# A change to a kernel

A Trainium2 kernel in raw Bass. Each change is traced through the code before it is run; then its result is given, and at the end why.

## The inputs

From the reference program:

~~~python
kernel_name = 'mk_adj_ffn_d2_adj_r2_13e86f'
~~~

The reference program's inputs, by name, type and shape:

~~~text
x: float32 [128, 128, 128]
adj: int32 [128, 128]
L0_gnn_W: float32 [128, 128]
L0_gnn_a: float32 [256, 1]
L0_ffn_gamma: float32 [128]
L0_ffn_beta: float32 [128]
L0_ffn_Wr: float32 [128, 8]
L0_ffn_br: float32 [8]
L0_ffn_W1: float32 [8, 128, 256]
L0_ffn_b1: float32 [8, 256]
L0_ffn_W2: float32 [8, 256, 128]
L0_ffn_b2: float32 [8, 128]
L1_gnn_W: float32 [128, 128]
L1_gnn_a: float32 [256, 1]
L1_ffn_router_w: float32 [32, 128]
L1_ffn_router_b: float32 [32]
L1_ffn_W1: float32 [32, 128, 32]
L1_ffn_b1: float32 [32, 32]
L1_ffn_W2: float32 [32, 32, 128]
L1_ffn_b2: float32 [32, 128]
~~~

## The kernel

This version passes the check below. Parts that the changes do not touch are left out, as marked.

~~~python
from contextlib import ExitStack
import concourse.bass as bass
from concourse import mybir
F32 = mybir.dt.float32
F32R = mybir.dt.float32r
BF16 = mybir.dt.bfloat16
I32 = mybir.dt.int32
U32 = mybir.dt.uint32
ALU = mybir.AluOpType
ACT = mybir.ActivationFunctionType
AX = mybir.AxisListType
P = 128
NGRAPH = 128
G = 4
T = G * P
NGROUP = NGRAPH // G
E0, H0 = 8, 256
C0 = H0 // P
E1, H1 = 32, 32
NCH = E1 * H1 // P
SLOTS = 8
assert E0 == SLOTS and NCH == SLOTS
# ... lines 23 to 31 stand in the diff
        self.n = 2 * j + (p - lag)
        self.fixed = isinstance(j, int)
    @property
    def par(self):
        return (self.p - self.lag) % 2
    @property
    def half(self):
        return self.j + (self.p - self.lag) // 2
    def live(self):
        return not self.fixed or 0 <= self.n < NGROUP
    def before(self, k):
        return At(self.j, self.p, self.lag + k)
    def count(self, per, k):
        if not self.fixed:
            return per * self.n + k
        if self.n < 0:
            return None
        return per * NGROUP if self.n >= NGROUP else per * self.n + k
def program(nc, x, adj, W_0, a_0, gamma, beta, Wr, br, W1_0, b1_0, W2_0, b2_0,
            W_1, a_1, rw, rb, W1_1, b1_1, W2_1, b2_1, out):
    ctx = ExitStack()
    with ctx:
        def sb(name, shape, dt=F32):
            return ctx.enter_context(nc.sbuf_tensor(name, shape, dt))
# ... lines 56 to 58 left out
        def sem(name):
            if name not in sems:
                sems[name] = ctx.enter_context(nc.semaphore(name))
            return sems[name]
        def after(eng, name, g, per=1, k=1):
            v = g.count(per, k)
            if v is not None:
                eng.wait_ge(sem(name), v)
# ... lines 67 to 71 left out
        Wg = [sb(f"Wg{l}", [P, P + 1]) for l in range(2)]
# ... lines 73 to 79 left out
        wr_sb = sb("wr_sb", [P, E0])
        brow = sb("brow", [P, E0])
        rw_row = sb("rw_row", [E1, P])
        rwT = sb("rwT", [P, E1])
        rbrow = sb("rbrow", [P, E1])
        iota_i = sb("iota_i", [P, E1], I32)
        iota = sb("iota", [P, E1])
# ... lines 87 to 94 left out
        v1hi = sb("v1hi", [P, E1 * H1], F32R)
        v1lo = sb("v1lo", [P, E1 * H1], F32R)
        v2hi = sb("v2hi", [P, NCH, P], F32R)
        v2lo = sb("v2lo", [P, NCH, P], F32R)
# ... lines 99 to 126 stand in the diff
        top = {k: sb(f"top{k}", [P, G, 8]) for k in "CF"}
        idx = {k: sb(f"idx{k}", [P, G, 8], U32) for k in "CF"}
        idf = {k: sb(f"idf{k}", [P, G, 2]) for k in "CF"}
        dif = sb("dif", [P, G])
        th = sb("th", [P, G])
# ... lines 132 to 136 left out
        wT = [sb(f"wT{p}", [64, T], F32R) for p in range(2)]
        wb = [sb(f"wb{s}", [P, T]) for s in range(2)]
        x1n = sb("x1n", [P, G, P])
        ohc = sb("ohc", [P, G, 3 * E1])
        ohT = [sb(f"ohT{p}", [3 * E1, T], F32R) for p in range(2)]
        with ExitStack() as early:
            def raw(name, shape, dt=F32):
# ... lines 144 to 151 left out
            selraw = raw("selraw", [96, E1 * H1])
            selhi = raw("selhi", [96, E1 * H1], F32R)
            arow = raw("arow", [P, 2, 2, P])
            wprod = raw("wprod", [P, 2, 2, P])
# ... lines 156 to 161 stand in the diff
        rhi = [sb(f"rhi{s}", [P, T], F32R) for s in range(2)]
        rlo = [sb(f"rlo{s}", [P, T], F32R) for s in range(2)]
        ym = [sb(f"ym{s}", [P, T]) for s in range(2)]
# ... lines 165 to 168 left out
        OB = pb("O")
        TP0 = pb("TP0")
        TP1 = pb("TP1")
        HB = pb("H")
        SB = pb("S")
        TPB = dict(A=TP0, B=TP0, C=TP0, E=TP1, F=TP1)
        def g4(t):
            return t[:, :].rearrange("p (g f) -> p g f", g=G)
        def each(body):
            def run(eng, *a):
                for i in range(FIRST):
                    body(i // 2, i % 2)
                with eng.Fori(FIRST // 2, NGROUP // 2) as j:
                    for p in range(2):
                        body(j, p)
# ... lines 184 to 191 stand in the diff
            else:
                after(eng, "d_l2", g.before(1), E0, E0 + s - 1)
# ... lines 194 to 199 left out
        xg = x.rearrange("(n g) t f -> n t g f", g=G)
# ... lines 201 to 203 left out
        def _(sp):
            def const(dst, src):
                sp.dma_start(dst, src).then_inc(sem("const_in"), 16)
# ... lines 207 to 223 left out
                const(c2raw[32 * r:32 * r + 32, :], b2_1)
            const(b2row[:, :], b2_0)
# ... lines 226 to 237 stand in the diff
                    sp.dma_start(og[g.n], fin[g.par][:, :, :]).then_inc(sem(f"stored{g.par}"), 16)
            body(sp)
            for p in range(2):
                sp.wait_ge(sem(f"stored{p}"), 16 * (NGROUP // 2))
        @block.gpsimd
        def _(pool):
# ... lines 244 to 254 left out
            pool.iota(iota_i[:, :], pattern=[[1, E1]], base=0, channel_multiplier=0).then_inc(sem("iota"), 1)
            pool.wait_ge(sem("b1_in"), 32)
            pool.wait_ge(sem("masked"), 1)
            pool.wait_ge(sem("iota"), 1)
# ... lines 259 to 264 left out
            def rstd(k, g):
# ... lines 266 to 269 left out
                if k != "C":
                    after(pool, f"xn{k}", g.before(1))
                    pool.tensor_tensor(rs[k][:, :], ve[k][:, :], neghalf[:, :], ALU.pow).then_inc(sem(f"rstd{k}"), 1)
# ... lines 273 to 281 left out
                pool.tensor_scalar(c[1], c[2], EPS, None, ALU.add).then_inc(sem("second"), 1)
# ... lines 283 to 285 left out
                after(pool, f"xn{k}", g.before(1))
                pool.tensor_tensor(rs[k][:, :], c[0], c[3], ALU.mult).then_inc(sem(f"rstd{k}"), 1)
            @each
# ... lines 289 to 306 stand in the diff
                        if e >= 2:
                            after(pool, "ysum", g, SLOTS - 1, e - 1)
                        to = acc[g.par]
                        pool.tensor_tensor(to[:, :], to[:, :], ym[e % 2][:, :], ALU.add).then_inc(sem("ysum"), 1)
            body(pool)
        @block.scalar
        def _(act):
            def xT_out(k, g):
                after(act, f"xn_ps{k}", g)
                if k in "AE":
                    after(act, f"s_ps{k}", g.before(1))
                    act.activation(xnT[k][:, :], TPB[k][:, :], ACT.Copy).then_inc(sem(f"xnT{k}"), 1)
                    return
                after(act, f"lg_ps{k}", g.before(1))
                after(act, f"xlo{k}", g.before(1))
                user, n = ("d_l1", E0 * C0) if k == "C" else ("m_l1", NCH)
                if k == "C":
                    act.activation(xnT[k][:, :], TPB[k][:, :], ACT.Identity, scale=gcol[:, 0:1], bias=bcol[:, 0:1])
                    after(act, user, g.before(2), n, n)
                    act.activation(xhi[k][g.par][:, :], TPB[k][:, :], ACT.Identity, scale=gcol[:, 0:1],
                                   bias=bcol[:, 0:1]).then_inc(sem(f"xnT{k}"), 1)
                else:
                    act.activation(xnT[k][:, :], TPB[k][:, :], ACT.Copy)
                    after(act, user, g.before(2), n, n)
# ... lines 331 to 344 stand in the diff
                    if g.live():
                        after(act, f"score{src}", g)
                        after(act, f"pr_ps{k}", g.before(1))
                        after(act, f"rsum{k}", g.before(1))
                        act.activation(pr[k][:, :, :], sc[src][:, :, :], ACT.Exp).then_inc(sem(f"pr{k}"), 1)
# ... lines 350 to 357 stand in the diff
                for s in range(SLOTS):
                    g = at["D"]
                    if g.live():
                        for c in range(C0):
# ... lines 362 to 367 left out
                            act.activation(hid[s % 2][c][:, :], ZB[c][:, :], ACT.Gelu,
                                           bias=b1col[:, n:n + 1]).then_inc(sem("gelu"), 1)
# ... lines 370 to 375 stand in the diff
                        else:
                            after(act, "ym", g.before(1), E0, E0 + s - 1)
                        act.activation(wb[s % 2][:, :], ZB[0][:, :], ACT.Copy).then_inc(sem("wb"), 1)
# ... lines 379 to 384 left out
                    if s == 0 and g.live():
                        after(act, "m_l2", g, NCH, NCH)
                        after(act, "out_ps", g.before(1))
# ... lines 388 to 420 stand in the diff
                            after(act, "m_l2", g.before(2), NCH, NCH)
                            act.activation(ohT[g.par][:, :], TP0[0:3 * E1, :], ACT.Copy).then_inc(sem("ohT"), 1)
            body(act)
        @block.vector
        def _(dve):
# ... lines 426 to 459 left out
            dve.wait_ge(sem("iota"), 1)
# ... lines 461 to 471 left out
            dve.tensor_copy(b1col[:, :], TP0[:, E1:E1 + E0 * C0]).then_inc(sem("cols"), 1)
            dve.wait_ge(sem("cols"), 1)
            def stats(k, g, xin):
                for n in range(G):
                    last = dve.bn_stats(st[k][:, n, :], xin[:, n, :])
                last.then_inc(sem(f"stats{k}"), 1)
# ... lines 478 to 480 left out
                for n in range(G):
                    last = dve.bn_aggr(mv[k][:, n, :], st[k][:, n, :])
                last.then_inc(sem(f"moments{k}"), 1)
            def norm(k, g, xin):
                after(dve, f"rstd{k}", g)
                after(dve, f"xn_ps{k}", g.before(1))
                for n in range(G):
# ... lines 488 to 501 stand in the diff
                                         ALU.max).then_inc(sem(f"leaky{k}"), 1)
                after(dve, f"leaky{k}", g)
                dve.reduce_max(em[k][:, :], sc[k][:, :, :], AX.X).then_inc(sem(f"rowmax{k}"), 1)
                after(dve, f"rowmax{k}", g)
                dve.tensor_tensor(sc[k][:, :, :], sc[k][:, :, :], em[k][:, :].unsqueeze(2).broadcast_to([P, G, P]),
                                  ALU.subtract).then_inc(sem(f"score{k}"), 1)
            def row_sums(k, g):
                after(dve, f"pr{k}", g)
                dve.reduce_sum(rsum[k][:, :], pr[k][:, :, :], AX.X).then_inc(sem(f"rsum{k}"), 1)
                after(dve, f"rsum{k}", g)
                after(dve, f"z{k}", g.before(1))
                dve.reciprocal(rinv[k][:, :], rsum[k][:, :]).then_inc(sem(f"rinv{k}"), 1)
            def attended(k, g):
                after(dve, f"rinv{k}", g)
                after(dve, f"att_ps{k}", g)
                if k == "B":
                    after(dve, "x1a", g.before(1))
                dve.tensor_tensor(z[k][:, :, :], g4(HB), rinv[k][:, :].unsqueeze(2).broadcast_to([P, G, P]),
                                  ALU.mult).then_inc(sem(f"z{k}"), 1)
                after(dve, f"z{k}", g)
            def logits(k, g, bias, n):
                after(dve, f"lg_ps{k}", g)
                dve.tensor_tensor(lg[k][:, :, :], SB[:, 0:G * n].rearrange("p (g e) -> p g e", g=G),
                                  bias[:, :].unsqueeze(1).broadcast_to([P, G, n]), ALU.add).then_inc(sem(f"lg{k}"), 1)
                started(dve)
                after(dve, f"lg{k}", g)
                for q in range(G):
                    last = dve.max(top[k][:, q, :], lg[k][:, q, :])
                last.then_inc(sem(f"top{k}"), 1)
                started(dve)
                after(dve, f"top{k}", g)
                for q in range(G):
                    last = dve.max_index(idx[k][:, q, :], top[k][:, q, :], lg[k][:, q, :])
                last.then_inc(sem(f"idx{k}"), 1)
                after(dve, f"idx{k}", g)
                dve.tensor_copy(idf[k][:, :, :], idx[k][:, :, 0:2]).then_inc(sem(f"idf{k}"), 1)
            @each
            def body(j, p):
# ... lines 540 to 564 stand in the diff
                    if g.live():
                        after(dve, "d_l2", g, E0, e + 1)
                        after(dve, "wb", g, E0, e + 1)
                        if e == 0:
                            after(dve, "y_ps", g.before(2))
                            to = acc[g.par]
                        else:
                            to = ym[e % 2]
                            if e >= 3:
                                after(dve, "ysum", g, SLOTS - 1, e - 2)
                            else:
                                after(dve, "ysum", g.before(1), SLOTS - 1, SLOTS - 1 + min(e - 2, 0))
                        dve.scalar_tensor_tensor(to[:, :], YB[:, :], b2col[:, e:e + 1], wb[e % 2][:, :], ALU.add,
                                                 ALU.mult).then_inc(sem("ym"), 1)
                    if M.live():
                        after(dve, "relu", M, NCH, s + 1)
                        m2_done(dve, M, s)
                        dve.scalar_tensor_tensor(rlo[s % 2][:, :], ZB[1][:, :], 0.0,
# ... lines 583 to 608 stand in the diff
                            dve.scalar_tensor_tensor(x3[F.par][:, :, :], z["F"][:, :, :], 0.0, x2[F.par][:, :, :], ALU.max,
                                                     ALU.add).then_inc(sem("x3"), 1)
                            after(dve, "x3", F)
                            stats("F", F, x3[F.par])
                        if E.live():
# ... lines 614 to 639 stand in the diff
                            dve.tensor_tensor(dif[:, :], top["C"][:, :, 0], top["C"][:, :, 1], ALU.subtract).then_inc(sem("dif"), 1)
                            after(dve, "idfC", C)
                            for n in range(2):
# ... lines 643 to 663 stand in the diff
                            dve.tensor_scalar(w01[:, 1, :], th[:, :], -0.5, 0.5, ALU.mult, ALU.add).then_inc(sem("w01"), 1)
# ... lines 665 to 670 left out
                            dve.tensor_tensor(wgt[:, :, :], ohw[:, 0, :, :], ohw[:, 1, :, :], ALU.add).then_inc(sem("wgt"), 1)
                            after(dve, "wgt", C)
                            after(dve, "wT_ps", C.before(1))
                            dve.tensor_copy(wcat[:, :, 0:E0].bitcast(F32R), wgt[:, :, :]).then_inc(sem("whi"), 1)
# ... lines 675 to 684 stand in the diff
            pe.wait_ge(sem("ident"), 1)
            pe.wait_ge(sem("const_in"), 16 * NCONST)
            pe.transpose(TP0[:, 0:E1], rw_row[:, :], ident[0:E1, 0:E1])
# ... lines 688 to 692 left out
            def turn(bank, src, done, n=P):
                for q in range(G):
                    last = pe.transpose(bank[0:n, q * P:(q + 1) * P], src[:, q, :], ident[:, :])
                last.then_inc(sem(done), 1)
# ... lines 697 to 714 stand in the diff
                    last = pe.matmul(HB[:, q * P:(q + 1) * P], prT[k][:, q * P:(q + 1) * P], hg[src][g.par][:, q, 0:P],
                                     start=(q == 0), stop=(q == G - 1), skip_group_check=True)
                last.then_inc(sem(f"att_ps{k}"), 1)
            def route(k, g, w, n):
                after(pe, f"xnT{k}", g)
                for q in range(G):
                    last = pe.matmul(SB[:, q * n:(q + 1) * n], xnT[k][:, q * P:(q + 1) * P], w[:, :],
                                     start=(q == 0), stop=(q == G - 1), skip_group_check=True)
                last.then_inc(sem(f"lg_ps{k}"), 1)
            @each
            def body(j, p):
                at = {k: At(j, p, lag) for k, lag in LAG.items()}
                A, B, C, D, E, F, M, O = (at[k] for k in "ABCDEFMO")
                def split(out_, w_hi, w_lo, k, g, stop, done):
# ... lines 729 to 731 left out
                    last = pe.matmul(out_[:, :], w_hi, lo[:, :], start=False, stop=stop)
# ... lines 733 to 745 left out
                def second_layer(g, e):
# ... lines 747 to 755 left out
                    for c in range(C0):
                        after(pe, f"hlo{c}", g, E0, e + 1)
# ... lines 758 to 776 stand in the diff
                    after(pe, "rlo", g, NCH, c + 1)
                    pe.matmul(OB[:, :], v2hi[:, c, :], rhi[c % 2][:, :], start=(c == 0), stop=False)
                    pe.matmul(OB[:, :], v2lo[:, c, :], rhi[c % 2][:, :], start=False, stop=False)
                    last = pe.matmul(OB[:, :], v2hi[:, c, :], rlo[c % 2][:, :], start=False, stop=False)
                    if c == NCH - 1:
                        last = pe.matmul(OB[:, :], c2[:, :], ohT[g.par][0:2 * E1, :], start=False, stop=True)
                    last.then_inc(sem("m_l2"), 1)
                for s in range(SLOTS):
                    if D.live():
                        if s == 0:
                            after(pe, "xloC", D)
                        for c in range(C0):
# ... lines 789 to 791 left out
                            split(ZB[c], w1hi[:, w], w1lo[:, w], "C", D, True, "d_l1")
# ... lines 793 to 798 stand in the diff
                        z_free(0, s, 1)
                        pe.matmul(ZB[0][:, :], spread[:, s * P:(s + 1) * P], wT[D.par][:, :], start=True,
                                  stop=True).then_inc(sem("wb_ps"), 1)
                    if M.live():
                        if s == 0:
                            after(pe, "xloF", M)
                            after(pe, "ohT", M)
                        z_free(1, s, 1)
                        w = slice(s * P, (s + 1) * P)
# ... lines 808 to 897 stand in the diff
                    if g.live():
# ... lines 899 to 917 left out
~~~

## The check

Each version is built for the chip and then run in the instruction-level simulator with its race detector on. The run must end, and the outputs must be finite and agree with the reference within bounds. A version can fail by a data race, a semaphore race, a deadlock, NaN or inf, wrong values, a read of memory that it has not written, or a refusal by the build. The simulator fills memory that was never written with NaN and refuses most reads of bytes that still belong to an earlier tile.

## Change 1, to the kernel above

~~~diff
--- before.py
+++ after.py
@@ -23,9 +23,9 @@
 EPS = 1e-5
 SLOPE = (0.2, 0.01)
 MASKED = -1e30
-LAG = dict(A=0, B=1, C=2, D=3, E=4, F=5, M=6, O=7)
+LAG = dict(A=0, a=1, B=2, C=3, D=4, E=5, e=6, F=7, M=8, O=9)
 NITER = NGROUP + LAG["O"]
-FIRST = 10
+FIRST = 12
 class At:
     def __init__(self, j, p, lag):
         self.j, self.p, self.lag = j, p, lag
@@ -99,28 +99,28 @@
         c2 = sb("c2", [64, P], F32R)
         sel = sb("sel", [96, E1 * H1], F32R)
         x0 = [sb(f"x0_{p}", [P, G, P]) for p in range(2)]
+        x0k = [sb(f"x0k_{p}", [P, G, P]) for p in range(2)]
         x1 = [sb(f"x1_{p}", [P, G, P]) for p in range(2)]
         x2 = [sb(f"x2_{p}", [P, G, P]) for p in range(2)]
         x3 = [sb(f"x3_{p}", [P, G, P]) for p in range(2)]
-        fin = [sb(f"fin{p}", [P, G, P]) for p in range(2)]
         st = {k: sb(f"st{k}", [P, G, 6]) for k in "ACEF"}
         mv = {k: sb(f"mv{k}", [P, G, 2]) for k in "ACEF"}
         ve = {k: sb(f"ve{k}", [P, G]) for k in "ACEF"}
         rs = {k: sb(f"rs{k}", [P, G]) for k in "ACEF"}
         v2t = sb("v2t", [P, 4, G])
-        xn = {k: sb(f"xn{k}", [P, G, P]) for k in "ACEF"}
+        xn = {k: sb(f"xn{k}", [P, G, P]) for k in "AE"}
+        xn["C"], xn["F"] = xn["A"], xn["E"]
         xnT = {k: sb(f"xnT{k}", [P, T]) for k in "ACEF"}
-        hg = {k: [sb(f"hg{k}{p}", [P, G, P + 1]) for p in range(2)] for k in "AE"}
-        tt = dict.fromkeys("AE", sb("tt", [P, G, P]))
+        hg = {k: [sb(f"hg{k}{p}", [P, G, P]) for p in range(2)] for k in "AE"}
+        s1 = {k: sb(f"s1{k}", [P, G]) for k in "AE"}
+        tt = {k: sb(f"tt{k}", [P, G, P]) for k in "AE"}
         em = {k: sb(f"em{k}", [P, G]) for k in "AE"}
         sc = {k: sb(f"sc{k}", [P, G, P]) for k in "AE"}
         pr = {k: sb(f"pr{k}", [P, G, P]) for k in "BF"}
-        prT = {k: sb(f"prT{k}", [P, T]) for k in "BF"}
         rsum = {k: sb(f"rsum{k}", [P, G]) for k in "BF"}
         rinv = {k: sb(f"rinv{k}", [P, G]) for k in "BF"}
         z = {k: sb(f"z{k}", [P, G, P]) for k in "BF"}
         zneg = sb("zneg", [P, G, P])
-        eneg = sb("eneg", [P, G, P])
         xhi = {k: [sb(f"xhi{k}{p}", [P, T], F32R) for p in range(2)] for k in "CF"}
         xlo = {k: [sb(f"xlo{k}{p}", [P, T], F32R) for p in range(2)] for k in "CF"}
         lg = {"C": sb("lgC", [P, G, E0]), "F": sb("lgF", [P, G, E1])}
@@ -156,6 +156,8 @@
             adj_i = raw("adj_i", [P, P], I32)
             adj_f = raw("adj_f", [P, P])
             adj_m = raw("adj_m", [P, 2, P])
+        prT = {k: sb(f"prT{k}", [P, T]) for k in "BF"}
+        fin = [sb(f"fin{p}", [P, G, P]) for p in range(2)]
         hid = [[sb(f"hid{s}{c}", [P, T]) for c in range(C0)] for s in range(2)]
         hhi = [[sb(f"hhi{s}{c}", [P, T], F32R) for c in range(C0)] for s in range(2)]
         hlo = [[sb(f"hlo{s}{c}", [P, T], F32R) for c in range(C0)] for s in range(2)]
@@ -184,8 +186,11 @@
                 for i in range(NGROUP, NITER):
                     body(i // 2, i % 2)
             return run
-        def h3():
-            return HB[:, 0:(G - 1) * (P + 1)].rearrange("p (g f) -> p g f", g=G - 1)
+        def h3(k):
+            return (HB if k == "A" else TP1)[:, 0:(G - 1) * (P + 1)].rearrange("p (g f) -> p g f", g=G - 1)
+        def h4(k):
+            n = "AE".index(k) * (P + 1)
+            return TP0[:, n:n + P + 1]
         def l2_done(eng, g, s):
             if s >= 2:
                 after(eng, "d_l2", g, E0, s - 1)
@@ -226,12 +231,22 @@
             for r in range(2):
                 sp.dma_start(selraw[32 * r:32 * r + 32, :].rearrange("e (f h) -> e f h", f=E1),
                              b1_1.rearrange("e (u h) -> e u h", u=1).broadcast_to([E1, E1, H1])).then_inc(sem("b1_in"), 16)
+            def load(g):
+                if g.before(2).live():
+                    sp.wait_ge(sem(f"kept{g.par}"), 16 * g.half)
+                sp.dma_start(x0[g.par][:, :, :], xg[g.n]).then_inc(sem(f"x0_in{g.par}"), 16)
             @each
             def body(j, p):
                 g = At(j, p, LAG["A"])
                 if g.live():
-                    after(sp, "x1", g.before(2))
-                    sp.dma_start(x0[g.par][:, :, :], xg[g.n]).then_inc(sem(f"x0_in{g.par}"), 16)
+                    load(g)
+                g = At(j, p, LAG["a"])
+                if g.live():
+                    if g.before(2).live():
+                        after(sp, "x1", g.before(2))
+                    else:
+                        after(sp, "xnA", g)
+                    sp.dma_start(x0k[g.par][:, :, :], x0[g.par][:, :, :]).then_inc(sem(f"kept{g.par}"), 16)
                 g = At(j, p, LAG["O"])
                 if g.live():
                     after(sp, "fin", g)
@@ -289,18 +304,15 @@
             def body(j, p):
                 at = {k: At(j, p, lag) for k, lag in LAG.items()}
                 for s in range(SLOTS):
-                    if s == 2 and at["C"].live():
-                        rstd("C", at["C"])
-                    if s == 3:
-                        for k in "FEA":
-                            if at[k].live():
-                                rstd(k, at[k])
                     g = at["D"]
                     if g.live():
                         after(pool, "hhi1", g, E0, s + 1)
                         l2_done(pool, g, s)
                         pool.tensor_tensor(hlo[s % 2][1][:, :], hid[s % 2][1][:, :], hhi[s % 2][1][:, :].bitcast(F32),
                                            ALU.subtract).then_inc(sem("hlo1"), 1)
+                    for k, slot in (("C", 2), ("F", 4), ("E", 5), ("A", 6)):
+                        if s == slot and at[k].live():
+                            rstd(k, at[k])
                     g, e = (at["D"].before(1), SLOTS - 1) if s == 0 else (at["D"], s - 1)
                     if g.live() and e >= 1:
                         after(pool, "ym", g, SLOTS, e + 1)
@@ -331,14 +343,14 @@
                     act.activation(xhi[k][g.par][:, :], TPB[k][:, :], ACT.Copy).then_inc(sem(f"xnT{k}"), 1)
             def h_out(k, g):
                 after(act, f"h_ps{k}", g)
+                after(act, f"s1{k}", g)
                 after(act, f"att_ps{'B' if k == 'A' else 'F'}", g.before(2))
-                after(act, f"raw{k}", g.before(2))
-                act.activation(hg[k][g.par][:, 0:G - 1, :], h3(), ACT.Copy)
-                act.activation(hg[k][g.par][:, G - 1, :], TPB[k][:, 0:P + 1], ACT.Copy).then_inc(sem(f"h{k}"), 1)
+                act.activation(hg[k][g.par][:, 0:G - 1, :], h3(k)[:, :, 0:P], ACT.Copy)
+                act.activation(hg[k][g.par][:, G - 1, :], h4(k)[:, 0:P], ACT.Copy).then_inc(sem(f"h{k}"), 1)
             def prT_out(k, g):
                 after(act, f"pr_ps{k}", g)
                 after(act, f"att_ps{k}", g.before(1))
-                act.activation(prT[k][:, :], TPB[k][:, :], ACT.Copy).then_inc(sem(f"prT{k}"), 1)
+                act.activation(prT[k][:, :], TP1[:, :], ACT.Copy).then_inc(sem(f"prT{k}"), 1)
             def exps(at):
                 for k, src in (("F", "E"), ("B", "A")):
                     g = at[k]
@@ -350,8 +362,7 @@
                 g = at["C"]
                 if g.live():
                     after(act, "zneg", g)
-                    after(act, "x1", g.before(1))
-                    act.activation(eneg[:, :, :], zneg[:, :, :], ACT.Exp).then_inc(sem("eneg"), 1)
+                    act.activation(zneg[:, :, :], zneg[:, :, :], ACT.Exp).then_inc(sem("eneg"), 1)
             @each
             def body(j, p):
                 at = {k: At(j, p, lag) for k, lag in LAG.items()}
@@ -370,6 +381,8 @@
                         after(act, "gelu", g, E0 * C0, C0 * s + 1)
                         l2_done(act, g, s)
                         act.activation(hhi[s % 2][0][:, :], hid[s % 2][0][:, :], ACT.Copy).then_inc(sem("hhi0"), 1)
+                        after(act, "gelu", g, E0 * C0, C0 * s + 2)
+                        act.activation(hhi[s % 2][1][:, :], hid[s % 2][1][:, :], ACT.Copy).then_inc(sem("hhi1"), 1)
                         after(act, "wb_ps", g, E0, s + 1)
                         if s >= 2:
                             after(act, "ym", g, E0, s - 1)
@@ -388,33 +401,32 @@
                         act.activation(oT[:, :], OB[:, :], ACT.Relu).then_inc(sem("oT"), 1)
                     if s == 0:
                         exps(at)
-                    if s == 1 and at["F"].live():
+                    if s == 1:
+                        for k in "ae":
+                            if at[k].live():
+                                after(act, "h_psE", at["e"])
+                                h_out(k.upper(), at[k])
+                    if s == 2 and at["F"].live():
                         prT_out("F", at["F"])
-                    if s == 3 and at["C"].live():
-                        xT_out("C", at["C"])
                     if s == 4:
-                        if at["F"].live():
-                            xT_out("F", at["F"])
-                        if at["A"].live():
-                            xT_out("A", at["A"])
-                    if s == 5:
                         if at["C"].live():
-                            after(act, "dif", at["C"])
-                            act.activation(th[:, :], dif[:, :], ACT.Tanh, scale=0.5).then_inc(sem("tanh"), 1)
+                            xT_out("C", at["C"])
                         if at["B"].live():
                             prT_out("B", at["B"])
-                        if at["E"].live():
-                            xT_out("E", at["E"])
-                    if s == 6 and at["A"].live():
-                        h_out("A", at["A"])
+                    if s == 5 and at["F"].live():
+                        xT_out("F", at["F"])
+                    if s == 6 and at["C"].live():
+                        after(act, "dif", at["C"])
+                        act.activation(th[:, :], dif[:, :], ACT.Tanh, scale=0.5).then_inc(sem("tanh"), 1)
                     if s == 7:
+                        for k in "AE":
+                            if at[k].live():
+                                xT_out(k, at[k])
                         g = at["C"]
                         if g.live():
                             after(act, "wT_ps", g)
                             after(act, "wb_ps", g.before(2), E0, E0)
                             act.activation(wT[g.par][:, :], TP0[0:64, :], ACT.Copy).then_inc(sem("wT"), 1)
-                        if at["E"].live():
-                            h_out("E", at["E"])
                         g = at["F"]
                         if g.live():
                             after(act, "oh_ps", g)
@@ -488,14 +500,18 @@
                     last = dve.tensor_scalar(xn[k][:, n, :], xin[:, n, :], mv[k][:, n, 0:1], rs[k][:, n:n + 1],
                                              ALU.subtract, ALU.mult)
                 last.then_inc(sem(f"xn{k}"), 1)
+            def raw_scores(k, g):
+                after(dve, f"h_ps{k}", g)
+                after(dve, f"raw{k}", g.before(1))
+                dve.tensor_copy(s1[k][:, 0:G - 1], h3(k)[:, :, P])
+                dve.tensor_copy(s1[k][:, G - 1:G], h4(k)[:, P:P + 1]).then_inc(sem(f"s1{k}"), 1)
+                after(dve, f"s1{k}", g)
+                after(dve, f"s_ps{k}", g)
+                after(dve, f"leaky{k}", g.before(1))
+                dve.tensor_tensor(tt[k][:, :, :], g4(SB), s1[k][:, :].unsqueeze(2).broadcast_to([P, G, P]),
+                                  ALU.add).then_inc(sem(f"raw{k}"), 1)
             def scores(k, g):
                 l = "AE".index(k)
-                after(dve, f"h{k}", g)
-                after(dve, f"s_ps{k}", g)
-                other = g.before(-4) if k == "E" else g.before(5)
-                after(dve, "leakyA" if k == "E" else "leakyE", other)
-                dve.tensor_tensor(tt[k][:, :, :], g4(SB), hg[k][g.par][:, :, P:P + 1].broadcast_to([P, G, P]),
-                                  ALU.add).then_inc(sem(f"raw{k}"), 1)
                 after(dve, f"raw{k}", g)
                 after(dve, f"pr{'B' if k == 'A' else 'F'}", g.before(1))
                 dve.scalar_tensor_tensor(sc[k][:, :, :], tt[k][:, :, :], SLOPE[l], tt[k][:, :, :], ALU.mult,
@@ -540,25 +556,21 @@
                 at = {k: At(j, p, lag) for k, lag in LAG.items()}
                 A, B, C, D, E, F, M, O = (at[k] for k in "ABCDEFMO")
                 for s in range(SLOTS):
-                    if s == 3:
-                        if C.live():
-                            norm("C", C, x1n)
-                        if F.live():
-                            norm("F", F, x3[F.par])
-                    if s == 4:
-                        if A.live():
-                            norm("A", A, x0[A.par])
-                        if E.live():
-                            norm("E", E, x2[E.par])
+                    if s == 3 and C.live():
+                        after(dve, "xn_psA", A.before(1))
+                        norm("C", C, x1n)
+                    if s == 5 and F.live():
+                        after(dve, "xn_psE", E.before(1))
+                        norm("F", F, x3[F.par])
+                    if s == 6 and E.live():
+                        after(dve, "xn_psF", F)
+                        norm("E", E, x2[E.par])
+                    if s == 7 and A.live():
+                        after(dve, "xn_psC", C)
+                        norm("A", A, x0[A.par])
                     if D.live():
-                        after(dve, "gelu", D, E0 * C0, C0 * s + 2)
+                        after(dve, "hhi0", D, E0, s + 1)
                         l2_done(dve, D, s)
-                        if s >= 2:
-                            after(dve, "hlo1", D, E0, s - 1)
-                        else:
-                            after(dve, "hlo1", D.before(1), E0, E0 + s - 1)
-                        dve.tensor_copy(hhi[s % 2][1][:, :], hid[s % 2][1][:, :]).then_inc(sem("hhi1"), 1)
-                        after(dve, "hhi0", D, E0, s + 1)
                         dve.tensor_tensor(hlo[s % 2][0][:, :], hid[s % 2][0][:, :], hhi[s % 2][0][:, :].bitcast(F32),
                                           ALU.subtract).then_inc(sem("hlo0"), 1)
                     g, e = (D.before(1), SLOTS - 1) if s == 0 else (D, s - 1)
@@ -583,26 +595,34 @@
                                                  rhi[s % 2][:, :].bitcast(F32), ALU.max,
                                                  ALU.subtract).then_inc(sem("rlo"), 1)
                     if s == 1:
+                        for k in "ae":
+                            if at[k].live():
+                                after(dve, "h_psE", at["e"])
+                                raw_scores(k.upper(), at[k])
                         if C.live():
                             after(dve, "x1c", C.before(1))
-                            dve.scalar_tensor_tensor(x1n[:, :, :], z["B"][:, :, :], 0.0, x0[C.par][:, :, :], ALU.max,
+                            dve.wait_ge(sem(f"kept{C.par}"), 16 * (C.half + 1))
+                            dve.scalar_tensor_tensor(x1n[:, :, :], z["B"][:, :, :], 0.0, x0k[C.par][:, :, :], ALU.max,
                                                      ALU.add).then_inc(sem("x1a"), 1)
                             after(dve, "x1a", C)
                             after(dve, "eneg", C)
-                            dve.scalar_tensor_tensor(x1n[:, :, :], eneg[:, :, :], 1.0, x1n[:, :, :],
+                            dve.scalar_tensor_tensor(x1n[:, :, :], zneg[:, :, :], 1.0, x1n[:, :, :],
                                                      ALU.subtract, ALU.add).then_inc(sem("x1"), 1)
                             after(dve, "x1", C)
                             stats("C", C, x1n)
-                        if F.live():
-                            row_sums("F", F)
-                        if B.live():
-                            row_sums("B", B)
                     if s == 2:
                         if O.live():
                             after(dve, "out_ps", O)
                             if O.before(2).live():
                                 dve.wait_ge(sem(f"stored{O.par}"), 16 * O.half)
                             dve.tensor_tensor(fin[O.par][:, :, :], g4(TP0), x3[O.par][:, :, :], ALU.add).then_inc(sem("fin"), 1)
+                        if F.live():
+                            row_sums("F", F)
+                        if B.live():
+                            row_sums("B", B)
+                        if at["a"].live():
+                            scores("A", at["a"])
+                    if s == 3:
                         if F.live():
                             attended("F", F)
                             after(dve, "fin", F.before(2))
@@ -614,26 +634,21 @@
                             after(dve, "y_ps", E)
                             after(dve, "x3", E.before(2))
                             dve.tensor_tensor(x2[E.par][:, :, :], g4(TP0), x1[E.par][:, :, :], ALU.add).then_inc(sem("x2"), 1)
+                    if s == 4:
+                        if E.live():
                             after(dve, "x2", E)
                             stats("E", E, x2[E.par])
                         if C.live():
                             after(dve, "x2", C.before(2))
                             dve.tensor_copy(x1[C.par][:, :, :], x1n[:, :, :]).then_inc(sem("x1c"), 1)
-                    if s == 3:
-                        if C.live():
                             after(dve, "xnTC", C)
                             after(dve, "d_l1", C.before(2), E0 * C0, E0 * C0)
                             dve.tensor_tensor(xlo["C"][C.par][:, :], xnT["C"][:, :], xhi["C"][C.par][:, :].bitcast(F32),
                                               ALU.subtract).then_inc(sem("xloC"), 1)
+                    if s == 5:
                         if A.live():
                             dve.wait_ge(sem(f"x0_in{A.par}"), 16 * (A.half + 1))
                             stats("A", A, x0[A.par])
-                    if s == 4:
-                        if F.live():
-                            after(dve, "xnTF", F)
-                            after(dve, "m_l1", F.before(2), NCH, NCH)
-                            dve.tensor_tensor(xlo["F"][F.par][:, :], xnT["F"][:, :], xhi["F"][F.par][:, :].bitcast(F32),
-                                              ALU.subtract).then_inc(sem("xloF"), 1)
                         if C.live():
                             logits("C", C, brow, E0)
                             after(dve, "tanh", C.before(1))
@@ -643,21 +658,21 @@
                                 dve.tensor_tensor(oh2[:, n, :, :], iota[:, 0:E0].unsqueeze(1).broadcast_to([P, G, E0]),
                                                   idf["C"][:, :, n:n + 1].broadcast_to([P, G, E0]),
                                                   ALU.is_equal).then_inc(sem("oh2"), 1)
-                    if s == 5 and F.live():
-                        logits("F", F, rbrow, E1)
-                        after(dve, "idfF", F)
-                        after(dve, "oh_ps", F.before(1))
-                        for r in range(3):
-                            op = ALU.not_equal if r == 2 else ALU.is_equal
-                            last = dve.tensor_tensor(ohc[:, :, r * E1:(r + 1) * E1],
-                                                     iota[:, :].unsqueeze(1).broadcast_to([P, G, E1]),
-                                                     idf["F"][:, :, 0:1].broadcast_to([P, G, E1]), op)
-                        last.then_inc(sem("ohc"), 1)
                     if s == 6:
-                        if B.live():
-                            attended("B", B)
-                            after(dve, "eneg", B.before(1))
-                            dve.tensor_scalar(zneg[:, :, :], z["B"][:, :, :], 0.0, None, ALU.min).then_inc(sem("zneg"), 1)
+                        if F.live():
+                            after(dve, "xnTF", F)
+                            after(dve, "m_l1", F.before(2), NCH, NCH)
+                            dve.tensor_tensor(xlo["F"][F.par][:, :], xnT["F"][:, :], xhi["F"][F.par][:, :].bitcast(F32),
+                                              ALU.subtract).then_inc(sem("xloF"), 1)
+                            logits("F", F, rbrow, E1)
+                            after(dve, "idfF", F)
+                            after(dve, "oh_ps", F.before(1))
+                            for r in range(3):
+                                op = ALU.not_equal if r == 2 else ALU.is_equal
+                                last = dve.tensor_tensor(ohc[:, :, r * E1:(r + 1) * E1],
+                                                         iota[:, :].unsqueeze(1).broadcast_to([P, G, E1]),
+                                                         idf["F"][:, :, 0:1].broadcast_to([P, G, E1]), op)
+                            last.then_inc(sem("ohc"), 1)
                         if C.live():
                             after(dve, "tanh", C)
                             dve.tensor_scalar(w01[:, 0, :], th[:, :], 0.5, 0.5, ALU.mult, ALU.add)
@@ -675,10 +690,13 @@
                             after(dve, "whi", C)
                             dve.tensor_tensor(wcat[:, :, 32:32 + E0], wgt[:, :, :], wcat[:, :, 0:E0],
                                               ALU.subtract).then_inc(sem("wcat"), 1)
-                        if A.live():
-                            scores("A", A)
-                    if s == 7 and E.live():
-                        scores("E", E)
+                    if s == 7:
+                        if B.live():
+                            attended("B", B)
+                            after(dve, "x1", B.before(1))
+                            dve.tensor_scalar(zneg[:, :, :], z["B"][:, :, :], 0.0, None, ALU.min).then_inc(sem("zneg"), 1)
+                        if at["e"].live():
+                            scores("E", at["e"])
             body(dve)
         @block.tensor
         def _(pe):
@@ -697,18 +715,19 @@
             def rows(k, g):
                 after(pe, f"xn{k}", g)
                 turn(TPB[k], xn[k], f"xn_ps{k}")
-            def front(k, g, zB):
+            def front_h(k, g):
                 l = "AE".index(k)
                 after(pe, f"xnT{k}", g)
+                for q in range(G):
+                    to = h3(k)[:, q, :] if q < G - 1 else h4(k)
+                    last = pe.matmul(to, xnT[k][:, q * P:(q + 1) * P], Wg[l][:, :], start=(q in (0, G - 1)),
+                                     stop=(q >= G - 2), skip_group_check=True)
+                last.then_inc(sem(f"h_ps{k}"), 1)
+            def front_s(k, g):
+                l = "AE".index(k)
                 pe.matmul(SB[:, :], wa2rep[l][:, :], xnT[k][:, :], start=True, stop=False)
                 pe.matmul(g4(SB), identb[:, :], mask[l][:, :].unsqueeze(1).broadcast_to([P, G, P]), start=False,
                           stop=True).then_inc(sem(f"s_ps{k}"), 1)
-                after(pe, "zB", zB)
-                for q in range(G):
-                    to = h3()[:, q, :] if q < G - 1 else TPB[k][:, 0:P + 1]
-                    last = pe.matmul(to, xnT[k][:, q * P:(q + 1) * P], Wg[l][:, :], start=(q in (0, G - 1)),
-                                     stop=(q >= G - 2), skip_group_check=True)
-                last.then_inc(sem(f"h_ps{k}"), 1)
             def attend(k, src, g):
                 after(pe, f"prT{k}", g)
                 for q in range(G):
@@ -758,19 +777,16 @@
                         last = pe.matmul(YB[:, :], w2hi[:, C0 * e + c, :], hlo[e % 2][c][:, :], start=False,
                                          stop=(c == C0 - 1))
                     last.then_inc(sem("d_l2"), 1)
-                def tp0_free():
-                    for name, g in (("fin", O), ("x2", E), ("xnTC", C), ("xnTA", A), ("prTB", B), ("hA", A), ("wT", C),
-                                    ("ohT", F)):
-                        after(pe, name, g.before(1))
-                def tp1_free():
-                    for name, g in (("prTF", F), ("xnTF", F), ("xnTE", E), ("hE", E)):
-                        after(pe, name, g.before(1))
-                def h_free():
-                    for name, g in (("zF", F), ("zB", B), ("hA", A), ("hE", E)):
-                        after(pe, name, g.before(1))
-                def s_free():
-                    for name, g in (("lgC", C), ("lgF", F), ("rawA", A), ("rawE", E)):
-                        after(pe, name, g.before(1))
+                users = {
+                    "TP0": (("hA", at["a"]), ("hE", at["e"]), ("fin", O), ("x2", E), ("xnTC", C), ("xnTA", A), ("wT", C),
+                            ("ohT", F)),
+                    "TP1": (("hE", at["e"]), ("prTF", F), ("prTB", B), ("xnTF", F), ("xnTE", E)),
+                    "H": (("hA", at["a"]), ("zF", F), ("zB", B)),
+                    "S": (("rawA", at["a"]), ("rawE", at["e"]), ("lgC", C), ("lgF", F)),
+                }
+                def free(bank, n):
+                    for m, (name, g) in enumerate(users[bank]):
+                        after(pe, name, g if m < n else g.before(1))
                 def second_chunk(g, c):
                     if c == 0:
                         after(pe, "oT", g.before(1))
@@ -793,6 +809,24 @@
                     g, e = (D.before(1), SLOTS - 1) if s == 0 else (D, s - 1)
                     if g.live():
                         second_layer(g, e)
+                    if s == 1:
+                        a, b = at["a"], at["e"]
+                        if a.live():
+                            free("H", 0)
+                            free("TP0", 0)
+                            front_h("A", a)
+                        if b.live():
+                            free("TP1", 0)
+                            for m, (name, g) in enumerate(users["TP0"]):
+                                if m != 0:
+                                    after(pe, name, g.before(1))
+                            front_h("E", b)
+                        if a.live():
+                            free("S", 0)
+                            front_s("A", a)
+                        if b.live():
+                            free("S", 1)
+                            front_s("E", b)
                     if D.live():
                         if s == 0:
                             after(pe, "wT", D)
@@ -808,90 +842,62 @@
                         zb = ZB[1]
                         split(zb, v1hi[:, w], v1lo[:, w], "F", M, False, None)
                         pe.matmul(zb[:, :], sel[:, w], ohT[M.par][:, :], start=False, stop=True).then_inc(sem("m_l1"), 1)
-                    if s == 1:
+                    if s == 2:
+                        if F.live():
+                            free("TP1", 1)
+                            after(pe, "prF", F)
+                            turn(TP1, pr["F"], "pr_psF")
                         if O.live():
                             after(pe, "oT", O)
-                            tp0_free()
+                            free("TP0", 2)
                             for q in range(G):
                                 last = pe.transpose(TP0[:, q * P:(q + 1) * P], oT[:, q * P:(q + 1) * P], ident[:, :])
                             last.then_inc(sem("out_ps"), 1)
+                    if s == 3:
                         if F.live():
-                            tp1_free()
-                            after(pe, "prF", F)
-                            turn(TP1, pr["F"], "pr_psF")
-                    if s == 2:
-                        if F.live():
-                            h_free()
+                            free("H", 1)
                             attend("F", "E", F)
                         if E.live():
-                            tp0_free()
-                            after(pe, "fin", O)
+                            free("TP0", 3)
                             after(pe, "ysum", E, SLOTS - 1, SLOTS - 1)
                             for q in range(G):
                                 last = pe.transpose(TP0[:, q * P:(q + 1) * P], acc[E.par][:, q * P:(q + 1) * P], ident[:, :])
                             last.then_inc(sem("y_ps"), 1)
-                    if s == 3 and C.live():
-                        tp0_free()
-                        after(pe, "fin", O)
-                        after(pe, "x2", E)
-                        rows("C", C)
                     if s == 4:
+                        if C.live():
+                            free("TP0", 4)
+                            rows("C", C)
+                        if B.live():
+                            free("TP1", 2)
+                            after(pe, "prB", B)
+                            turn(TP1, pr["B"], "pr_psB")
+                    if s == 5:
                         if F.live():
-                            tp1_free()
-                            after(pe, "prTF", F)
+                            free("TP1", 3)
                             rows("F", F)
+                        if C.live():
+                            free("S", 2)
+                            route("C", C, wr_sb, E0)
+                    if s == 6:
+                        if F.live():
+                            free("S", 3)
+                            route("F", F, rwT, E1)
+                        if B.live():
+                            free("H", 2)
+                            attend("B", "A", B)
+                    if s == 7:
+                        if E.live():
+                            free("TP1", 4)
+                            rows("E", E)
                         if A.live():
-                            tp0_free()
-                            after(pe, "xnTC", C)
+                            free("TP0", 5)
                             rows("A", A)
                         if C.live():
-                            s_free()
-                            route("C", C, wr_sb, E0)
-                    if s == 5:
-                        if F.live():
-                            s_free()
-                            after(pe, "lgC", C)
-                            route("F", F, rwT, E1)
-                        if B.live():
-                            tp0_free()
-                            after(pe, "xnTC", C)
-                            after(pe, "xnTA", A)
-                            after(pe, "prB", B)
-                            turn(TP0, pr["B"], "pr_psB")
-                        if E.live():
-                            tp1_free()
-                            after(pe, "prTF", F)
-                            after(pe, "xnTF", F)
-                            rows("E", E)
-                    if s == 6:
-                        if B.live():
-                            h_free()
-                            after(pe, "zF", F)
-                            attend("B", "A", B)
-                        if A.live():
-                            s_free()
-                            after(pe, "lgC", C)
-                            after(pe, "lgF", F)
-                            tp0_free()
-                            after(pe, "prTB", B)
-                            front("A", A, B)
-                    if s == 7:
-                        if C.live():
-                            tp0_free()
-                            after(pe, "prTB", B)
-                            after(pe, "hA", A)
+                            free("TP0", 6)
                             after(pe, "wcat", C)
                             turn(TP0, wcat, "wT_ps", 96)
-                        if E.live():
-                            after(pe, "rawA", A)
-                            after(pe, "lgF", F)
-                            after(pe, "hA", A)
-                            front("E", E, B)
                         if F.live():
-                            after(pe, "hA", A)
-                            after(pe, "wT", C)
-                            tp0_free()
-                            after(pe, "prTB", B)
+                            free("TP0", 7)
                             after(pe, "ohc", F)
                             turn(TP0, ohc, "oh_ps", 3 * E1)
                     g, c = (M.before(1), NCH - 1) if s == 0 else (M, s - 1)
~~~

### Trace

1. The diff, hunk by hunk.
- `LAG`: new lags a=1 and e=6; B=2, C=3, D=4, E=5, F=7, M=8, O=9; `FIRST` 12.
- Buffers: `x0k` and `s1` added; `xn["C"]`/`xn["F"]` alias A/E; `tt` per key; `eneg` removed; `hg` is P wide; `prT` and `fin` move below the `early` region.
- `h3`/`h4`: A uses HB and TP0[0:129]; E uses TP1 and TP0[129:258].
- SP: `load`, and the `x0`→`x0k` copy with semaphore `kept`.
- Pool: `rstd` at slots 2, 4, 5, 6.
- ACT: `h_out` waits `s1`; `prT` always reads TP1; exp is in place in `zneg`; `hhi1` comes to ACT; slots are rearranged.
- DVE: `raw_scores` at slot 1; `scores` at slot 2 (A) and 7 (e); the others are moved.
- PE: `front` splits into `front_h`/`front_s` at slot 1, placed before the D `wb` and M parts; the `users` table and `free(bank, n)` are new.

2. Space. `x0k` adds 2 × 4 × 128 × 4 = 4096 B and two `xn` tiles leave, -4096 B. The second `tt` adds 2048 B and `eneg` gives back 2048 B. `s1` adds 32 B and `hg` loses 4 × 16 = 64 B. `prT` and `fin` (8192 B) move into the region reused after `early`. Growth outside that region is not positive; the total cannot be formed from the printed lines.

3. Does the load into `x0` overwrite data still in use? For group 2, lag 0, j=1: `g.half` = 1, so SP waits `kept0` ≥ 16, the full increment of group 0's copy. The Trainium skill's DMA page says that only the full 16 means all data landed. DVE's `norm("A")` also reads `x0`. For a middle group n, the copy waits for `x1` of n-2, which DVE makes at iteration n+1, slot 1. That follows `raw_scores`, which waits on `h_psA` of n, and that stems from `xnA` of n. For groups 0 and 1 the branch `after(sp, "xnA", g)` holds it directly. `x0k` is reused only after `x1` of n-2. This closes.

4. In-place `zneg`. DVE writes it for B at slot 7 after `x1` of the group before. At iteration i, B is i-2 and C is i-3, so `x1` of i-3 was made at slot 1 of the same iteration. ACT's exp waits `zneg`, and DVE's second use waits `eneg`. Between them `x1a` uses `z["B"]`, not `zneg`. This closes on `after(dve, "eneg", C)`.

5. The `xn` aliases. C's norm waits `xn_psA` of `A.before(1)`, made at PE slot 7 of the iteration before; A's waits `xn_psC` of C, slot 4. For E/F: F's norm waits `xn_psE` of `E.before(1)`, E's waits `xn_psF` of F. PE issues rows C 4, F 5, E 7, A 7. Each turn is complete before the overwrite.

6. PSUM at slot 1. `front_h("E")` starts a group in TP0 beside A's finished single matmul. Clearing bits leaves data alone, and nothing accumulates onto A's part. PE's write into TP0 could meet a reader of A's part, but both DVE and ACT first wait `h_psE`. One pair remains: ACT's `hg["A"]` copy from TP0[0:128] and DVE's `s1["E"]` copy from TP0 column 257. ACT waits `s1A` but not `s1E`, and DVE's E part waits nothing from ACT. This is an unordered read against a read in one bank; the Trainium skill's PSUM page counts such pairs as collisions on the chip. Whether the check reports it is not shown. By cost, ACT copies 384 columns of HB first while DVE works through 512 columns of SB, so an overlap in time is possible but not certain. It can first occur at iteration 6, when e goes live.

7. Slot 1 wait order for PE. In each slot PE issues the D first-layer splits, `second_layer`, the new front block at s=1, the D `wb` matmul, then the M split with `m_l1`. In the front block, `front_s("E", b)` is preceded by `free("S", 1)`. `users["S"][0]` is `("rawA", at["a"])`, and m=0 < 1, so the wait is for `rawA` of the present a, not of the one before. What must DVE finish before it makes `rawA`?

8. DVE, slot 1, in order: `hhi0` and `hlo0`; `ym` for e=0; then
`if M.live(): after(dve, "relu", M, NCH, s + 1)` with the `rlo` instruction; only after it `if s == 1: for k in "ae": ... raw_scores(...)`. The D part must be tested before M's.
- `hhi0` count 2 needs gelu of slot 1, from `d_l1` issued by PE before its front block. ACT makes `hhi0` before it waits on `wb_ps`.
- `ym` for e=0 needs `d_l2` 1, from `second_layer(e=0)`, also before the front block, and `wb` 1, from slot 0.
So D alone does not block DVE.

9. Iterations 6 and 7: a and e are live, M (lag 8) has n = -2 and -1. `M.live()` is false in the unrolled part, so DVE reaches `raw_scores("A")`. `front_h` and `front_s("A")` have been issued by PE, `rawA` is raised, and PE goes on. No stop here.

10. Iteration 8 (j=4, p=0, unrolled because `FIRST` is 12): a is group 7, e is group 2, M is group 0, all live. At slot 1 DVE waits `relu` ≥ 8·0 + 2 = 2. The ACT relu lines are left out, but DVE reads `ZB[1]` as chunk s with `rhi[s % 2]`, and PE fills `ZB[1]` with chunk s in slot s through `w = slice(s * P, (s + 1) * P)`. Relu number 2 therefore needs chunk 1, whose last matmul raises `m_l1` to 2. That matmul stands in PE's stream after the front block.

11. Also on ACT at slot 1, `after(act, "wb_ps", g, E0, s + 1)` needs the second `wb` matmul of D (group 4): count 8·4 + 2 = 34. That too comes after the front block in PE's stream, so ACT stops before its later slot 1 work.

12. The cycle at iteration 8, slot 1:
- PE waits `rawA` ≥ 8 before `front_s("E")`, with M's chunk 1 behind it.
- DVE waits `relu` ≥ 2 before `rlo`, with `raw_scores("A")` behind it.
- ACT waits `wb_ps` ≥ 34 (and for chunk 1), both behind PE's wait.
`rawA` stands at 7, from a's groups 0 to 6. Could another instruction raise it? Its only increment is in `raw_scores`. Could PE pass the wait? The matmuls behind it are in program order; the Trainium skill allows only weight loads to be pulled ahead, and a semaphore wait halts the stream. In the removed code the wait for `rawA` stood at slot 7, after that slot's M split, so it did not enclose the split.

13. Remaining places. Scores for B are made for a at iteration i-1, slot 2, and read at iteration i, slot 0, with B = i-2: matched. F reads e's from slot 7 of the iteration before: matched. `hg` reuse waits `att_ps` of two groups before: satisfied. The reuse of the `early` bytes by `prT` depends on setup lines left out.

14. Weighing. The read pair on TP0 is a possible conflict, dependent on timing and on how reads are counted. The cycle between PE, DVE and ACT is certain at iteration 8 on every schedule, with the engines' streams fixed as printed. The forecast is a deadlock at slot 1 of the first iteration in which M is live.

Verdict before the run: it deadlocks (chance of passing: 3 in 100).

### Result

The version failed with a data race.

~~~text
PsumBankConflict: PSUM bank conflict (core 0): Activation READ(TP0) and the earlier DVE READ(TP0) both use PSUM bank 4, partitions 0-31, and nothing orders them: the earlier instruction is DVE instruction #313 and engine Activation is only synchronized with DVE instructions through #311.
Prior Instruction I-4898 : DVE TensorCopy out=[dt.float32@s1E_set+3:[[4, 128], [1, 1]]] in=[dt.float32@TP0_set+257:[[512, 128], [1, 1]]]  update:S[s1E]++1
Current Instruction I-1798 : ACT Activation out=[dt.float32@hgA1_set+384:[[512, 128], [1, 128]]] in=[dt.float32@TP0_set:[[512, 128], [1, 128]], 0, 1, 0] func=ActivationFunctionType.Copy  update:S[hA]++1
~~~

## Trying a fix

Step 6 found it: DVE #313, `s1E` from TP0 column 257, meets ACT's `hgA1` copy; ACT is ordered only through #311. ACT must await `s1E`. The iteration 8 cycle of step 12 would remain, so `front_s("E", b)` must follow M's split.

~~~diff
--- before.py
+++ after.py
@@ -405,5 +405,5 @@
                         for k in "ae":
                             if at[k].live():
-                                after(act, "h_psE", at["e"])
+                                after(act, "s1E", at["e"])
                                 h_out(k.upper(), at[k])
                     if s == 2 and at["F"].live():
@@ -825,7 +825,4 @@
                             free("S", 0)
                             front_s("A", a)
-                        if b.live():
-                            free("S", 1)
-                            front_s("E", b)
                     if D.live():
                         if s == 0:
@@ -843,4 +840,7 @@
                         split(zb, v1hi[:, w], v1lo[:, w], "F", M, False, None)
                         pe.matmul(zb[:, :], sel[:, w], ohT[M.par][:, :], start=False, stop=True).then_inc(sem("m_l1"), 1)
+                    if s == 1 and at["e"].live():
+                        free("S", 1)
+                        front_s("E", at["e"])
                     if s == 2:
                         if F.live():
~~~

`s1E` follows `h_psE` and both DVE reads of TP0, so ACT's copies come after them. DVE reaches `s1E` without needing `hA`. PE now issues M's chunk 1 and D's `wb` matmul before waiting for `rawA`, so `relu`, `rlo` and `raw_scores` can advance. Counts and space are unchanged. The remaining risk is a fault in iterations the first run never reached, or in left-out reuse waits; it is moderate. Chance of passing: 77 in 100.

The patched version passed the check.

The pass confirms the two changes together. It does not prove the cycle of step 12, which no run reported, and the patched version was not run on a chip. The wait on `s1E` cures the race. It stands before all of `h_out`, so it also holds ACT's HB copy for A, which needs only `s1A`. Both uses of "must" in the text before the patch are too strong: DVE could wait for `hA` before E's copies, or run `raw_scores` before its `relu` wait.

## Why change 1 failed

The rule is in the message and on the PSUM page that step 6 names: two engines that access one bank and quadrant at the same time collide, reads against reads included. Disjoint columns do not help, and waiting for PE's write does not order its two readers.

Before the change, E's last graph went to TP1, PE waited for `hA` before `front("E", E, B)`, and DVE took the score column from `hg` in SBUF.

For the cycle, the rule is that a wait in an engine's stream must not depend on work placed behind it. The old wait for `rawA` stood after slot 7's M split.

On a chip the results could be wrong: if the reads overlap, that page gives error 1004 and mostly wrong data for the readers. Whether they overlap in time is not run.

The trace in hindsight. Step 6 found the exact pair and dated it to iteration 6, but weighed it by an overlap in time that it called "possible but not certain". Step 14 then ranked the iteration 8 cycle above it, and its forecast of a deadlock as the result was wrong. The detector asks for an ordering edge, so the missing edge was enough, and iteration 6 comes before 8.

Step 6's timing was also wrong. With D live, ACT waits for `wb_ps` of slot 1 before `h_out`. PE issues that matmul after `front_s("E", b)`, behind the wait for `rawA`. ACT's HB copy therefore cannot run beside DVE's A pass over SB. The #311 of the message likely reflects this chain.

The second fault, the cycle of steps 10 to 12, stands up on recount. It was never run alone, because the race stopped the failing version first. It also rests on ACT's relu lines, which are left out: that relu number 2 needs chunk 1 is inferred from the printed DVE and PE code.

To carry over. When two engines access the same PSUM bank and quadrant, require a semaphore path between their accesses, reads and disjoint columns included. Check this anew when a change packs two results into one bank. Rank an unordered pair by the iteration where it first occurs, not by estimated overlap.
